# A change to a kernel

A Trainium2 kernel in Tile. Each change is traced through the code before it is run; then its result is given, and at the end why.

## The inputs

From the reference program:

~~~python
kernel_name = 'mk_gnn_ffn_d1_gnn_r16_9a5b85'
~~~

The reference program's inputs, by name, type and shape:

~~~text
x: float32 [3125, 256]
src: int32 [103125]
dst: int32 [103125]
L0_gnn_W_in: float32 [256, 256]
L0_gnn_b_in: float32 [256]
L0_gnn_W_out: float32 [256, 256]
L0_gnn_b_out: float32 [256]
L0_ffn_gamma: float32 [256]
L0_ffn_beta: float32 [256]
L0_ffn_Wr: float32 [256, 8]
L0_ffn_br: float32 [8]
L0_ffn_W1: float32 [8, 256, 512]
L0_ffn_b1: float32 [8, 512]
L0_ffn_W2: float32 [8, 512, 256]
L0_ffn_b2: float32 [8, 256]
~~~

## The kernel

This version passes the check below. Parts that the changes do not touch are left out, as marked.

~~~python
from contextlib import ExitStack
import concourse.bass as bass
import concourse.tile as tile
from concourse import mybir
from concourse.ap import dram_disjoint_views
from concourse.bass import ds
from concourse.masks import make_identity
from concourse._compat import with_exitstack
F32 = mybir.dt.float32
F16 = mybir.dt.float16
F32R = mybir.dt.float32r
BF16 = mybir.dt.bfloat16
I32 = mybir.dt.int32
# ... lines 14 to 16 left out
AX = mybir.AxisListType
P = 128
N = 3125
D = 256
NT = 25
LAST = N - (NT - 1) * P
HP = P // 2
ORDER = (*range(NT - 2), NT - 1, NT - 2)
NE = 103125
NCH = (NE + P - 1) // P
G = 12
NCP = NCH + G
CG = (NCH + P - 1) // P
CLAST = NCH - (CG - 1) * P
STEPS = 6
NE_X = 8
H = 512
HT = H // P
EPS = 1e-5
W = 16
HALF = 4
NH = NT * P // (W * HALF)
NG = NT * P // W // 2
CK = 5
CAP = CK * P
ROW = CAP + 8
SPAN = ((0, 8), (2, 12), (5, 16), (8, 16), (12, 16))
NEP = NCP * P
S = 5
SEEN = 20
SLOT = 256
ROUNDS = -(-N // SLOT)
ALL = ROUNDS * NE_X
NS = -(-2 * N // SLOT) + NE_X - 1
SOON = 4
NSLOT = 27 - SOON
READY = ((10 - SOON, 5), (16 - SOON, 10), (21 - SOON, 15), (24 - SOON, 20))
LIST = 27 * P
# ... lines 55 to 62 stand in the diff
def bcast(src, n):
    return bass.AP(tensor=src.tensor, offset=src.offset, ap=[[0, P], [1, n]])
def general_diffusion(tc, x, src_pm, dst_pm, dst_cm, w_in, b_in_pm, w_out, b_out_sb, eps_sb, ident, acc):
    nc = tc.nc
    gctx = ExitStack()
    work = gctx.enter_context(tc.tile_pool(name="g_work", bufs=2))
    const = gctx.enter_context(tc.tile_pool(name="g_const", bufs=1))
    dram = gctx.enter_context(tc.tile_pool(name="g_dram", bufs=1, space=bass.MemoryType.DRAM))
    t0 = const.tile([P, NT, D + 1], F32, name="g_t0")
    t1 = const.tile([P, NT, D], F32, name="g_t1")
    inv_deg = const.tile([P, NT], F32, name="g_inv_deg")
    w_in_sb = const.tile([P, 2, D], F32, name="g_w_in")
    nc.sync.dma_start(w_in_sb, w_in.rearrange("(k p) o -> p k o", p=P))
    w_out_sb = const.tile([P, 2, D], F32, name="g_w_out")
    nc.sync.dma_start(w_out_sb, w_out.rearrange("(k p) o -> p k o", p=P))
    adj = dram.tile([NT, P, NT * P], F32, name="g_adj")
    nc.vector.memset(t0[:, :, D:D + 1], 1.0)
    nc.vector.memset(acc[:, NT - 1, :], 0.0)
    for t in range(NT):
        rows = LAST if t == NT - 1 else P
        nc.sync.dma_start(acc[:rows, t, :], x[t * P:t * P + rows, :])
    with tc.tile_pool(name="g_ps_in", bufs=2, space=bass.MemoryType.PSUM) as ps:
        for t in range(NT):
            st = work.tile([P, 6], F32, name="st")
            nc.vector.bn_stats(st, acc[:, t, :])
            m2 = work.tile([P, 2], F32, name="m2")
            nc.vector.bn_aggr(m2, st)
            rs = work.tile([P, 1], F32, name="rs")
            nc.scalar.activation(rs, m2[:, 1:2], AF.Sqrt, bias=eps_sb, scale=1.0)
            nc.vector.reciprocal(rs, rs)
            xn = work.tile([P, D], F32, name="xn")
            nc.vector.tensor_scalar(xn, acc[:, t, :], m2[:, 0:1], rs,
                                    op0=ALU.subtract, op1=ALU.mult)
            pt = ps.tile([P, 2, P], F32, name="pt")
            for k in range(2):
                nc.tensor.transpose(pt[:, k, :], xn[:, k * P:(k + 1) * P], ident)
# ... lines 99 to 114 left out
    with tc.tile_pool(name="g_blocks", bufs=2) as blocks:
        with ExitStack() as build:
            keys = build.enter_context(tc.tile_pool(name="g_keys", bufs=1))
            lim = keys.tile([1, 2 * NT], I32, name="lim")
            with tc.tile_pool(name="g_range", bufs=1) as rng, \
                    tc.tile_pool(name="g_ps_r", bufs=1, space=bass.MemoryType.PSUM) as ps:
                dc = rng.tile([P, CG, P], I32, name="dc")
# ... lines 122 to 128 left out
                for g0, g1, n in ((0, CG - 1, P), (CG - 1, CG, CLAST)):
                    nc.vector.tensor_reduce(lo[:n, g0:g1], dc[:n, g0:g1, :], axis=AX.X, op=ALU.min)
                    nc.vector.tensor_reduce(hi[:n, g0:g1], dc[:n, g0:g1, :], axis=AX.X, op=ALU.max)
                first = rng.tile([P, NT], F32, name="first")
                nc.gpsimd.iota(first, pattern=[[P, NT]], base=0, channel_multiplier=0,
                               allow_small_or_imprecise_dtypes=True)
                after = rng.tile([P, NT], F32, name="after")
                nc.gpsimd.iota(after, pattern=[[P, NT]], base=P, channel_multiplier=0,
                               allow_small_or_imprecise_dtypes=True)
                up = rng.tile([P, CG], F32, name="up")
                nc.gpsimd.iota(up, pattern=[[P, CG]], base=1, channel_multiplier=1,
                               allow_small_or_imprecise_dtypes=True)
                down = rng.tile([P, CG], F32, name="down")
                nc.gpsimd.iota(down, pattern=[[-P, CG]], base=NCH, channel_multiplier=-1,
# ... lines 143 to 145 left out
                for g in range(CG):
                    m = work.tile([P, NT], F32, name="m")
                    nc.vector.tensor_scalar(m, after, lo[:, g:g + 1], None, op0=ALU.is_gt)
# ... lines 149 to 157 left out
                nc.vector.tensor_reduce(top, pe1, axis=AX.X, op=ALU.max)
# ... lines 159 to 166 left out
            with tc.tile_pool(name="g_ints", bufs=1) as ints:
                si = ints.tile([P, NCP], I32, name="si")
                nc.scalar.dma_start(si, src_pm)
                di = ints.tile([P, NCP], I32, name="di")
                nc.scalar.dma_start(di, dst_pm)
                a = ints.tile([P, NCP], I32, name="a")
                b = ints.tile([P, NCP], I32, name="b")
# ... lines 174 to 182 left out
            nc.gpsimd.iota(places, pattern=[[1, NT * P]], base=-(NT * P // 2),
                           channel_multiplier=0, allow_small_or_imprecise_dtypes=True)
            lanes = keys.tile([P, P], F16, name="lanes")
            nc.gpsimd.iota(lanes, pattern=[[1, P]], base=0, channel_multiplier=0,
# ... lines 187 to 189 left out
            hot = build.enter_context(tc.tile_pool(name="g_hot", bufs=2))
            ps_a = build.enter_context(tc.tile_pool(name="g_ps_a", bufs=1, space=bass.MemoryType.PSUM))
            spans = [(s, min(s + 512, NT * P)) for s in range(0, NT * P, 512)]
            for j in range(NT):
# ... lines 194 to 199 left out
                with tc.For_i(c0, c1, G) as c:
                    key = hot.tile([P, G], F32, name="key")
                    nc.vector.tensor_scalar(key, dhi[:, ds(c, G)], float(j), FAR,
                                            op0=ALU.not_equal, op1=ALU.mult)
                    nc.vector.tensor_add(key, key, kk[:, ds(c, G)])
                    lane = hot.tile([P, G], F32, name="lane")
                    nc.vector.tensor_copy(lane, slo[:, ds(c, G)])
# ... lines 207 to 216 left out
                blk = blocks.tile([P, NT * P], F32, name="blk")
                for n, (s, t) in enumerate(spans):
                    if n % 2:
                        nc.scalar.copy(blk[:, s:t], pa[:, s:t])
                    else:
                        nc.vector.tensor_copy(blk[:, s:t], pa[:, s:t])
                nc.sync.dma_start(adj[j, :, :], blk)
                pd = ps_a.tile([P, D + 1], F32, name="pd")
                for i in range(NT):
                    nc.tensor.matmul(pd, blk[:, i * P:(i + 1) * P], t0[:, i, :],
# ... lines 227 to 232 left out
        with tc.tile_pool(name="g_ps_d", bufs=3, space=bass.MemoryType.PSUM) as ps:
            for step in range(2, STEPS + 1):
                old, new = (t1, t0) if step % 2 == 0 else (t0, t1)
                with tc.For_i(0, NT, 1) as j:
                    blk = blocks.tile([P, NT * P], F32, name="blk")
                    nc.sync.dma_start(blk, adj[ds(j, 1), :, :].rearrange("a p n -> p (a n)"))
                    pd = ps.tile([P, D], F32, name="pd")
                    for i in range(NT):
                        nc.tensor.matmul(pd, blk[:, i * P:(i + 1) * P], old[:, i, :D],
                                         start=(i == 0), stop=(i == NT - 1))
                    deg = work.tile([P, 1], F32, name="deg")
                    nc.vector.tensor_copy(deg, inv_deg[:, ds(j, 1)])
                    term = work.tile([P, D], F32, name="term")
                    nc.vector.tensor_scalar(term, pd, deg, 1.0 / step, op0=ALU.mult, op1=ALU.mult)
                    if step < STEPS:
                        nc.vector.tensor_copy(new[:, ds(j, 1), :D].rearrange("p a d -> p (a d)"), term)
                    there = acc[:, ds(j, 1), :].rearrange("p a d -> p (a d)")
# ... lines 250 to 272 left out
):
    nc = tc.nc
    const = ctx.enter_context(tc.tile_pool(name="const", bufs=1))
    work = ctx.enter_context(tc.tile_pool(name="work", bufs=2))
    dram = ctx.enter_context(tc.tile_pool(name="dram", bufs=1, space=bass.MemoryType.DRAM))
# ... lines 278 to 280 left out
    keys = build.enter_context(tc.tile_pool(name="keys", bufs=1))
    before = ExitStack()
    prep = before.enter_context(tc.tile_pool(name="prep", bufs=1))
    ps = before.enter_context(tc.tile_pool(name="ps_k", bufs=2, space=bass.MemoryType.PSUM))
    diffuse, evens = ExitStack(), ExitStack()
    t1 = diffuse.enter_context(tc.tile_pool(name="odd", bufs=1, side="right")).tile(
        [P, NT, 2 * D], F32R, name="t1")
    t0 = evens.enter_context(tc.tile_pool(name="even", bufs=1, side="right")).tile(
        [P, NT, 2 * D], F32R, name="t0")
    intro = ExitStack()
    given = intro.enter_context(tc.tile_pool(name="given", bufs=1, side="right"))
    acc = const.tile([P, NT, D], F32, name="acc")
    nc.vector.memset(acc[:, NT - 1, :], 0.0)
    first_i = prep.tile([NG, NCH], I32, name="first_i")
    di = prep.tile([P, NCP], I32, name="di")
# ... lines 296 to 298 left out
    si = prep.tile([P, NCP], I32, name="si")
# ... lines 300 to 319 left out
    big = const.tile([1, 1], I32, name="big")
# ... lines 321 to 336 left out
    nc.gpsimd.iota(steps, pattern=[[1, count], [0, 2]], base=0, channel_multiplier=0,
# ... lines 338 to 340 left out
    for k, (a, b) in enumerate(SPAN):
# ... lines 342 to 347 left out
    for n, v in enumerate(cuts):
        nc.vector.memset(below_t[:, n:n + 1], 0.5 - v)
    sign_of = keys.tile([P, len(tests)], F32, name="sign_of")
    for n, (_, _, v) in enumerate(tests):
        nc.vector.memset(sign_of[:, n:n + 1], v)
    low = keys.tile([NG, 2], F32, name="low")
    nc.gpsimd.iota(low, pattern=[[NG * W, 2]], base=0, channel_multiplier=W,
# ... lines 355 to 358 left out
    nc.gpsimd.iota(digits, pattern=[[8, 2], [1, 8]], base=0, channel_multiplier=0,
                   allow_small_or_imprecise_dtypes=True)
    of_i = keys.tile([NG, 2, 2], I32, name="of_i")
    nc.gpsimd.iota(of_i[:, 0, :], pattern=[[NG, 2]], base=0, channel_multiplier=1)
# ... lines 363 to 367 left out
    nc.gpsimd.iota(upto, pattern=[[1, NT]], base=0, channel_multiplier=0,
                   allow_small_or_imprecise_dtypes=True)
    eighth = keys.tile([NG, 2, 8], F16, name="eighth")
    nc.vector.tensor_tensor(eighth, upto[:, None, :8].to_broadcast([NG, 2, 8]),
                            of[:, 0, :, None].to_broadcast([NG, 2, 8]), op=ALU.is_equal)
# ... lines 373 to 376 left out
    nc.vector.tensor_tensor(twice, upto[:, None, :8].to_broadcast([NG, 2, 8]),
                            again[:, 0, :, None].to_broadcast([NG, 2, 8]), op=ALU.is_equal)
    nc.vector.tensor_tensor(twice, twice, again[:, 1, :, None].to_broadcast([NG, 2, 8]), op=ALU.mult)
    nc.vector.tensor_add(eighth, eighth, twice)
    in_tile = keys.tile([NG, 2, NT], F16, name="in_tile")
    nc.vector.tensor_tensor(in_tile, upto[:, None, :].to_broadcast([NG, 2, NT]),
                            of[:, 1, :, None].to_broadcast([NG, 2, NT]), op=ALU.is_equal)
# ... lines 384 to 388 left out
    lane_i = prep.tile([P, NCP], I32, name="lane_i")
# ... lines 390 to 394 left out
    none = prep.tile([P, ends], F16, name="none")
    nc.vector.tensor_scalar(none, si[:, NCP - ends:], 0.0, 2048.0, op0=ALU.is_lt, op1=ALU.mult)
    nc.vector.tensor_add(part[:, 2, NCP - ends:], part[:, 2, NCP - ends:], none)
# ... lines 398 to 420 left out
    row_i = prep.tile([NG, 2, P], I32, name="row_i")
    for g in range(2):
        nc.gpsimd.indirect_dma_start(
            row_i[:, g, :], None, dst_cm,
            bass.IndirectOffsetOnAxis(ap=chunk_i[:, g:g + 1], axis=0))
# ... lines 426 to 430 left out
    nc.vector.scalar_tensor_tensor(start_i, chunk, float(P), within, op0=ALU.mult, op1=ALU.add)
# ... lines 432 to 435 left out
    for g in range(2):
        nc.gpsimd.indirect_dma_start(
            rec[:, g, :, :].rearrange("p n v -> p (n v)"), None, edges,
            bass.IndirectOffsetOnAxis(ap=start_i[:, g:g + 1], axis=0))
# ... lines 440 to 469 left out
    nc.vector.tensor_tensor(deg_at, deg_h[:, :, None, :].to_broadcast([NG, 2, 8, W]),
                            eighth[:, :, :, None].to_broadcast([NG, 2, 8, W]), op=ALU.mult)
# ... lines 472 to 500 left out
    hot = build.enter_context(tc.tile_pool(name="hot", bufs=2, reuse_waits="tile"))
    build.enter_context(tc.tile_pool(name="gap", bufs=1)).tile([P, 128], mybir.dt.uint8, name="gap")
    blocks = build.enter_context(tc.tile_pool(name="blocks", bufs=2, reuse_waits="tile"))
    ps_a = build.enter_context(tc.tile_pool(name="ps_a", bufs=2, space=bass.MemoryType.PSUM,
                                            reuse_waits="tile"))
    proj = intro.enter_context(tc.tile_pool(name="proj", bufs=1, side="right"))
    ps_o = intro.enter_context(tc.tile_pool(name="ps_o", bufs=1, space=bass.MemoryType.PSUM, side="right"))
    ps_t = intro.enter_context(tc.tile_pool(name="ps_t", bufs=2, space=bass.MemoryType.PSUM, side="right"))
# ... lines 509 to 557 left out
    ps_1 = build.enter_context(tc.tile_pool(name="ps_1", bufs=2, space=bass.MemoryType.PSUM,
                                            reuse_waits="tile"))
    ps_b = build.enter_context(tc.tile_pool(name="ps_b", bufs=1, space=bass.MemoryType.PSUM,
# ... lines 561 to 568 left out
    def checked():
        nc.vector.tensor_mul(found, found, sign_of)
        nc.vector.tensor_reduce(bad[:, 2:3], found, axis=AX.X, op=ALU.add)
# ... lines 572 to 574 left out
        nc.vector.tensor_reduce(bad1, bad, axis=AX.X, op=ALU.add)
# ... lines 576 to 578 left out
        nc.vector.tensor_reduce(bad2, pb[:1, :P], axis=AX.X, op=ALU.add)
        nc.vector.tensor_scalar(big, bad2, 0.5, None, op0=ALU.is_gt)
    def build_tile(j):
        blk = blocks.tile([P, NT * P], F32R, name="blk")
        by_dst = blk.rearrange("p (i q) -> p q i", q=P)
        for h in (2 * j, 2 * j + 1):
            if h * HALF * W >= N:
                half = blk.rearrange("p (i q) -> p i q", q=P)
                nc.vector.tensor_copy(half[:, :, HP:], half[:, :, :HP].bitcast(F32))
# ... lines 588 to 590 left out
            nc.vector.tensor_tensor(
                left.rearrange("p k a l u -> p (k a) l u"),
                steps[:, None, :P, :].to_broadcast([P, nl, P, 2]),
                lane[:, h, :, :].rearrange("p k (a u) -> p (k a) u", u=2)[:, :, None, :]
                .to_broadcast([P, nl, P, 2]), op=ALU.is_equal)
            right = []
            for k, (a, b) in enumerate(SPAN):
                m = (b - a) * NT
                r = hot.tile([P, HALF // 2, m, 2], BF16, name=f"right{k}")
                nc.vector.tensor_tensor(
                    r, steps[:, None, :m, :].to_broadcast([P, HALF // 2, m, 2]),
                    place[:, h, k, :].rearrange("p (a u) -> p a u", u=2)[:, :, None, :]
                    .to_broadcast([P, HALF // 2, m, 2]), op=ALU.is_equal)
                right.append(r)
            for a in range(HALF // 2):
                n = 2 * h + a
                pa = (ps_b if j > 1 and n % 3 == 2 else ps_a).tile([P, 2, 512], F32, name="pa")
                for u in range(2):
                    for k, (lo, hi) in enumerate(SPAN):
                        nc.tensor.matmul(pa[:, u, lo * NT:hi * NT], left[:, k, a, :, u],
                                         right[k][:, a, :, u], start=(k == 0), stop=(k == CK - 1),
                                         skip_group_check=True)
                q = ((h % 2) * HALF + 2 * a) * W
                nc.scalar.copy(
                    by_dst[:, q:q + 2 * W, :].rearrange("p (u q) i -> p u q i", u=2),
                    pa[:, :, :W * NT].rearrange("p u (q i) -> p u q i", i=NT))
        full = (NT - 1) * P
        nc.sync.dma_start(blk[HP:, full:].bitcast(F32), blk[:HP, full:].bitcast(F32))
        stored.append(nc.sync.dma_start(adj[j], blk.bitcast(F32)))
        return blk
    def finish(j, pd, step, new):
        inv = inv_deg[:, step - 1, j:j + 1]
        low = work.tile([P, D], F32, name="low")
        lows.append(nc.scalar.activation(low, pd[:, D:], AF.Copy, scale=inv))
        term = work.tile([P, D], F32, name="term")
        put = nc.vector.scalar_tensor_tensor(term, pd[:, :D], inv, low, op0=ALU.mult, op1=ALU.add)
        if new is not None and j < NT - 1:
            split(new[:, j, :], term)
        elif new is not None:
            stack(new, term, step == 1)
        if step > 1:
            put = nc.vector.tensor_add(acc[:, j, :], acc[:, j, :], term)
        return put
    lows = []
    def add_late(j, t, bias):
        term = early.tile([P, D], F32, name="early")
        part = t[:, j, :].bitcast(F32)
        nc.vector.tensor_add(term, part[:, :D], part[:, D:])
        if bias:
            nc.vector.tensor_add(term, term, b_out_sb)
# ... lines 641 to 662 stand in the diff
    blk = build_tile(0)
    for j in range(NT):
        if 2 <= j < 12:
            n = 2 * YK // 10
# ... lines 667 to 675 stand in the diff
            n = D if i == NT - 1 else 2 * D
            nc.tensor.matmul(pd[:, :n], blk[:, i * P:(i + 1) * P], t0[:, i, :n],
                             start=(i == 0), stop=(i == NT - 2), skip_group_check=True)
        last = finish(j, pd, 1, t1)
        if 8 <= j < 8 + len(tests):
            check_spans(j - 8)
        elif j == 8 + len(tests):
            checked()
        blk = ahead
    build.close()
    best = const.tile([P, NT, 8], F32, name="best")
    who = const.tile([P, NT, 8], U32, name="who")
    g0 = const.tile([P, NT], F32, name="g0")
    g1 = const.tile([P, NT], F32, name="g1")
    sched = const.tile([1, 2, NS], I32, name="sched")
    rare = const.tile([1, 1], I32, name="rare")
    used = const.tile([1, NE_X], I32, name="used")
    roots, placed = [], []
    def make_router(kept, stack, soon):
        const2 = kept.enter_context(tc.tile_pool(name="const2", bufs=1, side="right"))
        gp = kept.enter_context(tc.tile_pool(name="table", bufs=1, side="right"))
        rows_pool = stack.enter_context(tc.tile_pool(name="rows", bufs=2, side="right"))
        ps = stack.enter_context(tc.tile_pool(name="ps_o", bufs=1, space=bass.MemoryType.PSUM))
        ps_r = ps
        work2 = stack.enter_context(tc.tile_pool(name="work2", bufs=2))
        state = {}
        gamma_sb = const2.tile([P, D], F32, name="gamma_sb")
        nc.scalar.dma_start(gamma_sb, bcast(gamma, D))
        beta_sb = const2.tile([P, D], F32, name="beta_sb")
        nc.scalar.dma_start(beta_sb, bcast(beta, D))
        wr_sb = const2.tile([P, 2, NE_X], F32, name="wr_sb")
        nc.scalar.dma_start(wr_sb, wr.rearrange("(k p) e -> p k e", p=P))
        br_sb = const2.tile([P, NE_X], F32, name="br_sb")
        nc.scalar.dma_start(br_sb, bcast(br, NE_X))
        eps_eps = const2.tile([P, 1], F32, name="eps_eps")
        nc.vector.memset(eps_eps, EPS * EPS)
        lane_f = const2.tile([P, 1], F32, name="lane_f")
        nc.gpsimd.iota(lane_f, pattern=[[0, 1]], base=0, channel_multiplier=1,
                       allow_small_or_imprecise_dtypes=True)
        row_f = const2.tile([P, P], F32, name="row_f")
        nc.gpsimd.iota(row_f, pattern=[[1, P]], base=0, channel_multiplier=0,
                       allow_small_or_imprecise_dtypes=True)
        before = const2.tile([P, P], BF16, name="before")
        nc.vector.tensor_scalar(before, row_f, lane_f, None, op0=ALU.is_gt)
        after = const2.tile([P, P], F32, name="after")
        nc.vector.tensor_scalar(after, row_f, lane_f, None, op0=ALU.is_lt)
        ones_b = const2.tile([P, P], BF16, name="ones_b")
        nc.vector.memset(ones_b, 1.0)
        ids = const2.tile([P, NE_X], F32, name="ids")
        nc.gpsimd.iota(ids, pattern=[[1, NE_X]], base=0, channel_multiplier=0,
                       allow_small_or_imprecise_dtypes=True)
        lists = const2.tile([P, NE_X], F32, name="lists")
        nc.gpsimd.iota(lists, pattern=[[LIST, NE_X]], base=0, channel_multiplier=0,
                       allow_small_or_imprecise_dtypes=True)
        node = const2.tile([P, NT, 2], I32, name="node")
        nc.gpsimd.iota(node, pattern=[[1, NT], [YK, 2]], base=0, channel_multiplier=NT)
# ... lines 732 to 734 left out
        nc.gpsimd.iota(aside, pattern=[[P, 2]], base=NULL + 2 * SLOT, channel_multiplier=1,
# ... lines 736 to 738 left out
        one_i = gp.tile([ALL, 2], I32, name="one_i")
        nc.gpsimd.iota(one_i, pattern=[[0, 2]], base=0, channel_multiplier=1)
        nc.vector.tensor_scalar(one_i[:, 0:1], one_i[:, 0:1], 3, None, op0=ALU.arith_shift_right)
        nc.vector.tensor_scalar(one_i[:, 1:2], one_i[:, 1:2], NE_X - 1, None, op0=ALU.bitwise_and)
        from_row = gp.tile([ALL, 1], F32, name="from_row")
        nc.vector.tensor_scalar(from_row, one_i[:, 0:1], float(SLOT), None, op0=ALU.mult)
        piece = gp.tile([ALL, 3], F32, name="piece")
        nc.vector.memset(piece, 1.0)
        nc.vector.tensor_copy(piece[:, 1:2], one_i[:, 1:2])
        nc.vector.tensor_scalar(piece[:, 0:1], piece[:, 1:2], float(LIST), None, op0=ALU.mult)
        nc.vector.tensor_add(piece[:, 0:1], piece[:, 0:1], from_row)
        spare = gp.tile([1, NS], F32, name="spare")
        nc.vector.memset(spare, -float(NULL))
        nc.vector.memset(spare[:, NSLOT - 1:NSLOT], -float(NULL + SLOT))
        ours = gp.tile([ALL, NE_X], F32, name="ours")
        nc.vector.tensor_scalar(ours, ids[:ALL], piece[:, 1:2], None, op0=ALU.is_equal)
        row_of = gp.tile([ALL, ROUNDS, NE_X], F32, name="row_of")
        nc.gpsimd.iota(row_of, pattern=[[SLOT, ROUNDS], [0, NE_X]], base=0, channel_multiplier=0,
                       allow_small_or_imprecise_dtypes=True)
        turn = gp.tile([ALL, NS], F32, name="turn")
        nc.gpsimd.iota(turn, pattern=[[1, NS]], base=0, channel_multiplier=0,
                       allow_small_or_imprecise_dtypes=True)
        counts = const2.tile([P, NT // S + 1, NE_X], BF16, name="counts")
        nc.vector.memset(counts[:, 0, :], 0.0)
        done = const2.tile([ALL, SOON], F32, name="done")
# ... lines 764 to 766 left out
        def route(t):
            s = t % S
            if s == 0:
                state["xg"] = rows_pool.tile([P, S, 2, DX], F32, name="xg")
                nc.gpsimd.tensor_copy(
                    state["xg"][:, :, :, D:].bitcast(I32).rearrange("p s k a -> p s (k a)"), node[:, t:t + S, :])
            xg = state["xg"]
# ... lines 774 to 790 left out
            pl = ps_r.tile([P, NE_X], F32, name="pl")
            for k in range(2):
                nc.tensor.matmul(pl, xt[:, k, :], wr_sb[:, k, :], start=(k == 0), stop=(k == 1))
            lg = work2.tile([P, NE_X], F32, name="lg")
            nc.vector.tensor_add(lg, pl, br_sb)
            nc.vector.max(best[:, t, :], lg)
            nc.vector.max_index(who[:, t, :], best[:, t, :], lg)
            if s < S - 1:
                return
            g = t - s
            whof = work2.tile([P, S, 2], F32, name="whof")
            nc.vector.tensor_copy(whof, who[:, g:g + S, :2])
            eq = work2.tile([P, S, 2, NE_X], F32, name="eq")
            nc.vector.tensor_tensor(eq, ids[:, None, None, :].to_broadcast([P, S, 2, NE_X]),
                                    whof[:, :, :, None].to_broadcast([P, S, 2, NE_X]),
# ... lines 806 to 808 left out
            both = work2.tile([P, S, NE_X], BF16, name="both")
            nc.vector.tensor_add(both, eq[:, :, 0, :], eq[:, :, 1, :])
            so_far = counts[:, g // S, :]
            pp = ps_r.tile([P, S, NE_X], F32, name="pl")
            nc.tensor.matmul(pp, before, both, start=True, stop=False, skip_group_check=True)
            nc.tensor.matmul(pp, ones_b, so_far[:, None, :].to_broadcast([P, S, NE_X]),
                             start=False, stop=False, skip_group_check=True)
            for q in range(S - 1):
                nc.tensor.matmul(pp[:, q + 1:, :], ones_b,
                                 both[:, q:q + 1, :].to_broadcast([P, S - 1 - q, NE_X]),
                                 start=False, stop=(q == S - 2), skip_group_check=True)
            here = work2.tile([P, NE_X], F32, name="here")
            nc.vector.tensor_reduce(here, both.rearrange("p s e -> p e s"), axis=AX.X, op=ALU.add)
            nc.vector.tensor_add(routed, routed, here)
            nc.vector.tensor_copy(counts[:, g // S + 1, :], routed)
            if soon and t == SEEN - 1:
                ps1 = ps_r.tile([ALL, SOON], F32, name="pl")
                nc.tensor.matmul(ps1, ones_b[:, :ALL], counts[:, g // S + 1, :SOON], start=True, stop=True)
                nc.vector.tensor_scalar(done, ps1, float(SLOT), 2.0, op0=ALU.is_ge, op1=ALU.mult)
            at_row = work2.tile([P, S, NE_X], F32, name="at_row")
            nc.vector.tensor_tensor(at_row, pp, lists[:, None, :].to_broadcast([P, S, NE_X]),
                                    op=ALU.add)
            nc.vector.tensor_tensor(eq, eq, at_row[:, :, None, :].to_broadcast([P, S, 2, NE_X]),
                                    op=ALU.mult)
            to_f = work2.tile([P, S, 2], F32, name="to_f")
            nc.vector.tensor_reduce(to_f, eq, axis=AX.X, op=ALU.add)
            if t == NT - 1:
                nc.vector.tensor_add(to_f[:, s, :], to_f[:, s, :], aside)
            to = work2.tile([P, S, 2], U32, name="to")
            nc.vector.tensor_copy(to, to_f)
            for q in range(S):
                for k in range(2):
                    placed.append(nc.gpsimd.indirect_dma_start(
                        xs_at[2 * (g + q) + k],
                        bass.IndirectOffsetOnAxis(ap=to[:, q, k:k + 1], axis=0),
                        xg[:, q, k, :], None))
        def lists_end():
# ... lines 846 to 853 stand in the diff
            nc.vector.reciprocal(per, per)
            nc.vector.tensor_tensor(ahead, row_of, per[:, None, :].to_broadcast([ALL, ROUNDS, NE_X]),
                                    op=ALU.mult)
            nc.vector.tensor_add(ahead[:, 0, :SOON], ahead[:, 0, :SOON], done)
            ahead = ahead.rearrange("p k e -> p (k e)")
            junk = gp.tile([ALL, ALL], F32, name="junk")
            mine = gp.tile([ALL, 1], F32, name="mine")
            nc.vector.scalar_tensor_tensor(junk, ahead, 1.0, ident[:ALL, :ALL], op0=ALU.mult, op1=ALU.mult,
                                           accum_out=mine)
            less = gp.tile([ALL, 2], F32, name="less")
            nc.vector.tensor_scalar(junk, ahead, mine, None, op0=ALU.is_lt, op1=ALU.add,
                                    accum_out=less[:, 0:1])
            nc.vector.scalar_tensor_tensor(junk, ahead, mine, after[:ALL, :ALL], op0=ALU.is_equal,
                                           op1=ALU.mult, accum_out=less[:, 1:2])
            none = gp.tile([ALL, 1], F32, name="none")
            nc.vector.tensor_scalar(none, mine, 1.0, 1000.0, op0=ALU.is_ge, op1=ALU.mult)
            rank = gp.tile([ALL, 1], F32, name="rank")
            nc.vector.scalar_tensor_tensor(rank, less[:, 0:1], less[:, 1:2], none, op0=ALU.add,
                                           op1=ALU.add)
            hit = gp.tile([ALL, NS], F32, name="hit")
            nc.vector.tensor_scalar(hit, turn, rank, None, op0=ALU.is_equal)
            pq = ps_r.tile([1, 3, NS], F32, name="pl")
            for n in range(3):
                nc.tensor.matmul(pq[:, n, :], piece[:, n:n + 1], hit, start=True, stop=True)
            nothing = gp.tile([1, NS], F32, name="nothing")
# ... lines 879 to 899 stand in the diff
                "p (n e) -> p n e", e=NE_X)
            nc.tensor.matmul(pg, ones_b[:, :ALL], counts[:, 1:1 + len(READY), :], start=True, stop=True)
            sooner = gp.tile([ALL, len(READY), NE_X], F32, name="sooner")
            nc.vector.tensor_tensor(sooner, pg, ours[:, None, :].to_broadcast([ALL, len(READY), NE_X]),
                                    op=ALU.mult)
            upto = gp.tile([ALL, len(READY)], F32, name="upto")
            nc.vector.tensor_reduce(upto, sooner, axis=AX.X, op=ALU.add)
            late = gp.tile([ALL, len(READY) + 1], BF16, name="late")
            there = gp.tile([ALL, 1], F32, name="there")
            nc.vector.tensor_scalar(there, mine, 1.0, None, op0=ALU.is_lt)
            for n, (i, _) in enumerate((*READY, (NSLOT, NT))):
                if n < len(READY):
                    nc.vector.tensor_scalar(upto[:, n:n + 1], upto[:, n:n + 1], from_row, there,
                                            op0=ALU.is_gt, op1=ALU.mult)
                nc.vector.scalar_tensor_tensor(
                    late[:, n:n + 1], rank, float(i), upto[:, n:n + 1] if n < len(READY) else there,
                    op0=ALU.is_ge, op1=ALU.mult)
            po = ps_x.tile([P, 2, SLOT], F32, name="px")[:1, 0, :len(READY) + 1]
            nc.tensor.matmul(po, ones_b[:ALL, 0:1], late, start=True, stop=True)
# ... lines 919 to 924 stand in the diff
            nc.scalar.activation(g1, g1, AF.Exp)
# ... lines 926 to 932 stand in the diff
            got = sums.tile([P, b - a, D], F32, name=f"got{k}_{a}")
            on[k].dma_start(got, ys[k * YK:(k + 1) * YK, :].rearrange("(p t) d -> p t d", t=NT)[:, a:b, :])
            both.append(got)
        return both
    def summed(both, a, t, on):
        m, (one, two) = rows(t), both
        nc.vector.scalar_tensor_tensor(one[:m, t - a, :], one[:m, t - a, :], g0[:m, t:t + 1],
                                       acc[:m, t, :], op0=ALU.mult, op1=ALU.add)
        nc.vector.scalar_tensor_tensor(one[:m, t - a, :], two[:m, t - a, :], g1[:m, t:t + 1],
                                       one[:m, t - a, :], op0=ALU.mult, op1=ALU.add)
        on.dma_start(out[t * P:t * P + m, :], one[:m, t - a, :])
    units = []
    def stages(ffn, deep, ps_x, ps_h, ps_y, few=None, some=8):
        def turned(got):
            px = ps_x.tile([P, 2, SLOT], F32, name="px")
            for h in range(2):
                for k in range(2):
                    nc.tensor.transpose(px[:, k, h * P:(h + 1) * P], got[0][:, h, k * P:(k + 1) * P], ident)
            xt = ffn.tile([P, 2, SLOT], F32, name="xt", bufs=few)
            nc.vector.tensor_copy(xt, px)
            return xt
        def hidden(got, xt):
            ht = ffn.tile([P, HT, SLOT], F32, name="ht", bufs=few)
            for q in range(HT):
                ph = ps_h.tile([P, SLOT], F32, name="ph")
                for k in range(2):
                    p = nc.tensor.matmul(ph, got[1][:, k, q * P:(q + 1) * P], xt[:, k, :],
                                         start=(k == 0), stop=(k == 1))
                units[:] = p, nc.scalar.activation(ht[:, q, :], ph, AF.Gelu, bias=got[3][:, q:q + 1],
                                                   scale=1.0)
            return ht
        def results(i, got, ht):
            for h in range(2):
                py = ps_y.tile([P, D], F32, name="py")
                for q in range(HT):
                    nc.tensor.matmul(py, ht[:, q, h * P:(h + 1) * P], got[2][:, q, :],
                                     start=(q == 0), stop=(q == HT - 1))
                y = deep.tile([P, D], F32, name="y", bufs=some)
                put = nc.vector.tensor_add(y, py, got[4])
                nc.gpsimd.indirect_dma_start(
                    ys_at[2 * i + h],
                    bass.IndirectOffsetOnAxis(ap=got[0][:, h, D:].bitcast(U32), axis=0), y, None)
            return put
        return turned, hidden, results
    def soon_rows(pool):
        got = []
        for e in range(SOON):
            xr = pool.tile([P, 2, DX], F32, name="xr", bufs=SOON)
            nc.sync.dma_start(xr, xs[e * LIST:e * LIST + SLOT, :].rearrange("(h p) d -> p h d", p=P))
# ... lines 982 to 998 left out
    def experts(a, b, sums=None):
        with tc.tile_pool(name="deep", bufs=5, reuse_waits="tile") as deep, \
                tc.tile_pool(name="ffn", bufs=3, reuse_waits="tile") as ffn, \
                tc.tile_pool(name="ps_x", bufs=2, space=bass.MemoryType.PSUM, reuse_waits="tile") as ps_x, \
                tc.tile_pool(name="ps_h", bufs=3, space=bass.MemoryType.PSUM, reuse_waits="tile") as ps_h, \
                tc.tile_pool(name="ps_y", bufs=3, space=bass.MemoryType.PSUM, reuse_waits="tile") as ps_y:
            turned, hidden, results = stages(ffn, deep, ps_x, ps_h, ps_y)
            def load(i):
                r = nc.values_load(sched[0:1, 0, i:i + 1], engines=[mybir.EngineType.SP],
                                   min_val=0, max_val=NULL + SLOT)
                e = nc.values_load(sched[0:1, 1, i:i + 1], engines=[mybir.EngineType.SP],
                                   min_val=0, max_val=NE_X - 1)
                xr = deep.tile([P, 2, DX], F32, name="xr")
                nc.sync.dma_start(xr, xs[ds(r, SLOT), :].rearrange("(h p) d -> p h d", p=P))
                w1_sb = ffn.tile([P, 2, H], F32, name="w1_sb")
                nc.sync.dma_start(w1_sb, w1[ds(e, 1)].rearrange("a (k p) h -> p (a k) h", p=P))
                w2_sb = ffn.tile([P, HT, D], F32, name="w2_sb")
                nc.sync.dma_start(w2_sb, w2[ds(e, 1)].rearrange("a (q p) d -> p (a q) d", p=P))
                b1_sb = ffn.tile([P, HT], F32, name="b1_sb")
                nc.sync.dma_start(b1_sb, b1[:, ds(e * HT, HT)])
                b2_sb = ffn.tile([P, D], F32, name="b2_sb")
                d = nc.sync.dma_start(b2_sb, b2[ds(e, 1), :].to_broadcast([P, D]))
                return xr, w1_sb, w2_sb, b1_sb, b2_sb, d.ins
            gone, left = 0, []
            got = [load(i) for i in range(a, min(a + 2, b))]
            xt = turned(got[0])
            for i in range(a, b):
                if i + 2 < b:
                    got.append(load(i + 2))
                for n, t in READY if sums else ():
                    if i == n:
                        with tc.issue_after(got[-1][-1]):
                            both = results_of(sums, gone, t)
                        left += [(both, gone, q) for q in range(gone, t)]
                        gone = t
                ht = hidden(got[0], xt)
                if i + 1 < b:
                    xt = turned(got[1])
                y = results(min(i, NSLOT), got[0], ht)
                got = got[1:]
                if sums and i in (1, 2):
                    with tc.issue_after(y.ins), tc.issue_after(units[-1].ins), tc.issue_after(units[-2].ins):
                        guards(ps_x) if i == 1 else gates()
                if i not in [n for n, _ in READY]:
                    with tc.issue_after(y.ins), tc.issue_after(got[-1][-1] if got else y.ins):
                        for one in left[:2]:
                            summed(*one, nc.sync)
                    left = left[2:]
            if sums:
                for one in left:
                    summed(*one, nc.sync)
                for q, r in ((gone, gone + 2), (gone + 2, NT)):
                    both = results_of(sums, q, r, (nc.sync, nc.scalar))
                    for t in range(q, r):
                        summed(both, q, t, nc.scalar if t % 2 else nc.sync)
    steps = ExitStack()
    early = steps.enter_context(tc.tile_pool(name="early", bufs=1))
    ps_d = steps.enter_context(tc.tile_pool(name="ps_d", bufs=2, space=bass.MemoryType.PSUM,
                                              reuse_waits="tile"))
    blocks = steps.enter_context(tc.tile_pool(name="blocks2", bufs=4, reuse_waits="tile"))
    for step in range(2, STEPS + 1):
        old, new = (t1, t0) if step % 2 == 0 else (t0, t1)
# ... lines 1061 to 1067 stand in the diff
        for j in range(NT):
            blk = blocks.tile([P, NT * P], F32R, name="blk")
            block = nc.sync.dma_start(blk.bitcast(F32), adj[j])
            if step == STEPS and j == NT - 1:
                with tc.issue_after(block.ins):
# ... lines 1073 to 1080 stand in the diff
                with tc.issue_after(last.ins):
                    add_late(j, new, step == 2)
            pd = ps_d.tile([P, 2 * D], F32, name="pd")
            for n, i in enumerate(ORDER):
                m = D if i == NT - 1 else 2 * D
                put = nc.tensor.matmul(pd[:, :m], blk[:, i * P:(i + 1) * P], old[:, i, :m],
                                       start=(i == 0), stop=(i == NT - 2), skip_group_check=True)
                if step == STEPS and j and n == 19:
                    with tc.issue_after(put.ins):
# ... lines 1090 to 1096 stand in the diff
        xt = turned(got[0])
        for e in range(SOON):
            ht = hidden(got[e], xt)
            if e + 1 < SOON:
                xt = turned(got[e + 1])
# ... lines 1102 to 1108 stand in the diff
    with tc.tile_pool(name="sum", bufs=1, side="right", reuse_waits="tile") as sums:
        experts(0, NSLOT, sums)
    kept.close()
    diffuse.close()
    with tc.If(nc.values_load(rare[0:1, 0:1], min_val=0, max_val=1) > 0):
        with tc.If(nc.values_load(big[0:1, 0:1], min_val=0, max_val=1) > 0):
            general_diffusion(tc, x, src_pm, dst_pm, dst_cm, w_in, b_in_pm, w_out, b_out_sb, eps_sb,
                              ident, acc)
            with tc.tile_pool(name="seen", bufs=1) as once:
# ... lines 1118 to 1131 stand in the diff
        with tc.tile_pool(name="sum2", bufs=1) as sums:
            for a in range(0, NT, S):
                both = results_of(sums, a, a + S)
                for t in range(a, a + S):
                    summed(both, a, t, nc.sync)
def kernel(**inputs):
    import numpy as _np
    import concourse.bacc as _bacc
    import concourse.tile as _tile
    from concourse import mybir as _mybir
    from concourse.bass_utils import run_bass_kernel_spmd as _run
    a = {k: _np.asarray(v) for k, v in inputs.items()}
    src, dst = a["src"], a["dst"]
    full = NCP * P - NE
    given = {
        "x": a["x"],
        "src_pm": _np.pad(src, (0, full), constant_values=-1).reshape(NCP, P).T,
        "dst_pm": _np.pad(dst, (0, full), mode="edge").reshape(NCP, P).T,
        "dst_cm": _np.pad(dst, (0, NCH * P - NE), mode="edge").reshape(NCH, P),
        "w_in": a["L0_gnn_W_in"].T,
        "b_in": a["L0_gnn_b_in"],
        "w_out": a["L0_gnn_W_out"].T,
        "b_out": a["L0_gnn_b_out"],
        "gamma": a["L0_ffn_gamma"],
        "beta": a["L0_ffn_beta"],
        "wr": a["L0_ffn_Wr"],
        "br": a["L0_ffn_br"],
        "w1": a["L0_ffn_W1"],
        "b1": a["L0_ffn_b1"].reshape(NE_X * HT, P).T,
        "w2": a["L0_ffn_W2"],
        "b2": a["L0_ffn_b2"],
    }
    nc = _bacc.Bacc("TRN2", target_bir_lowering=False, num_devices=1)
    arrays, args = {}, []
    for name, v in given.items():
        v = _np.ascontiguousarray(v)
# ... lines 1168 to 1175 left out
~~~

## The check

Each version is built for the chip and then run in the instruction-level simulator with its race detector on. The run must end, and the outputs must be finite and agree with the reference within bounds. A version can fail by a data race, a semaphore race, a deadlock, NaN or inf, wrong values, a read of memory that it has not written, or a refusal by the build. The simulator fills memory that was never written with NaN and refuses most reads of bytes that still belong to an earlier tile. Tile gives a tile its slot at its first write; tiles of one tag take their slots in the order in which the code first writes them, while other ready work may be reordered; a deadlock over slots is found when the kernel is built.

## Change 1, to the kernel above

~~~diff
--- before.py
+++ after.py
@@ -55,8 +55,8 @@
 NULL = NE_X * LIST
 XROWS = NULL + 3 * SLOT
 YK = NT * P
-PADS = NE_X + 2 + SOON
-YROWS = 2 * YK + PADS * SLOT
+YROWS = 2 * YK + (NE_X + 2) * SLOT
+CLEAR = 6
 DX = D + 1
 MID = 1562.0
 FAR = 8192.0
@@ -641,22 +641,18 @@
         nc.vector.tensor_add(acc[:, j, :], acc[:, j, :], term)
     xs = nc.dram_tensor("xs", (XROWS, DX), F32, kind="Internal").ap()
     ys = nc.dram_tensor("ys", (YROWS, D), F32, kind="Internal").ap()
-    xs_at = dram_disjoint_views(xs, 2 * NT + NE_X + 1 + SOON)
+    xs_at = dram_disjoint_views(xs, 2 * NT + NE_X)
     ys_at = dram_disjoint_views(ys, 2 * (NS + SOON))
     idle = build.enter_context(tc.tile_pool(name="idle", bufs=1, side="right"))
-    def pad_piece(n):
-        row = idle_rows[n % 2]
-        nc.gpsimd.iota(row[:, :, D:].bitcast(I32), pattern=[[P, 2], [1, 1]], base=2 * YK + n * SLOT,
-                       channel_multiplier=1)
-        if n < NE_X + 2:
-            to = xs_at[2 * NT + NE_X][NULL + (n - NE_X) * SLOT:NULL + (n - NE_X + 1) * SLOT, :]
-        else:
-            e = n - NE_X - 2
-            to = xs_at[2 * NT + NE_X + 1 + e][e * LIST:e * LIST + SLOT, :]
-        nc.sync.dma_start(to.rearrange("(h p) d -> p h d", p=P), row)
     idle_rows = [idle.tile([P, 2, DX], F32, name=f"row{n}") for n in range(2)]
     for row in idle_rows:
         nc.vector.memset(row, 0.0)
+    def pad_index(row, e):
+        nc.gpsimd.iota(row[:, :, D:].bitcast(I32), pattern=[[1, 2], [1, 1]], base=2 * YK + e * SLOT,
+                       channel_multiplier=2)
+    def padded_rows(row, a, n):
+        nc.sync.dma_start(xs[a:a + n * SLOT, :].rearrange("(k p h) d -> p k (h d)", p=P, h=2),
+                          row.rearrange("p h d -> p (h d)")[:, None, :].to_broadcast([P, n, 2 * DX]))
     nought = idle.tile([P, D], F32, name="nought")
     nc.vector.memset(nought, 0.0)
     stored = []
@@ -667,9 +663,18 @@
             with tc.issue_after(stored[-1].ins):
                 nc.sync.dma_start(ys[(j - 2) * n:(j - 1) * n, :].rearrange("(a p) d -> p a d", p=P),
                                   nought[:, None, :].to_broadcast([P, n // P, D]))
-        elif 12 <= j < 12 + PADS - NE_X:
+        if j >= NT - 2 * NE_X - 2:
+            e, half = divmod(j - NT + 2 * NE_X + 2, 2)
+            row = idle_rows[e % 2]
             with tc.issue_after(stored[-1].ins):
-                pad_piece(NE_X + j - 12)
+                if e == NE_X:
+                    row = idle_rows[half]
+                    pad_index(row, e + half)
+                    padded_rows(row, NULL + half * SLOT, 1)
+                else:
+                    if half == 0:
+                        pad_index(row, e)
+                    padded_rows(row, e * LIST + half * (CLEAR // 2) * SLOT, CLEAR // 2)
         ahead = build_tile(j + 1) if j + 1 < NT else None
         pd = ps_1.tile([P, 2 * D], F32, name="pd")
         for i in ORDER:
@@ -846,8 +851,6 @@
             so_far = counts[:, NT // S, :]
             pb = ps_r.tile([ALL, NE_X], F32, name="pl")
             nc.tensor.matmul(pb, ones_b[:, :ALL], so_far, start=True, stop=True)
-            pn = ps_r.tile([1, NE_X], F32, name="pl")
-            nc.tensor.matmul(pn, ones_b[:, 0:1], so_far, start=True, stop=True)
             ahead = gp.tile([ALL, ROUNDS, NE_X], F32, name="ahead")
             per = gp.tile([ALL, NE_X], F32, name="per")
             nc.vector.tensor_scalar(per, pb, 1.0, None, op0=ALU.max)
@@ -879,21 +882,19 @@
             nc.vector.scalar_tensor_tensor(nothing, pq[:, 2, :], 1.0, spare, op0=ALU.subtract, op1=ALU.mult)
             nc.vector.tensor_tensor(sched[:, 0, :], pq[:, 0, :], nothing, op=ALU.add)
             nc.vector.tensor_copy(sched[:, 1, :], pq[:, 1, :])
+            state["rank"] = rank, mine, none
+        def padded(pad, pn):
+            nc.tensor.matmul(pn, ones_b[:, 0:1], counts[:, NT // S, :], start=True, stop=True)
             nc.vector.tensor_copy(used, pn)
-            state["rank"] = rank, mine, none
-        def padding(pad):
-            for h, some in enumerate(pad):
-                n = NE_X // len(pad)
-                nc.vector.memset(some, 0.0)
-                nc.gpsimd.iota(some[:, :, :, D:].bitcast(I32), pattern=[[SLOT, n], [1, 2], [1, 1]],
-                               base=2 * YK + h * n * SLOT, channel_multiplier=2)
-        def padded(pad):
+            nc.vector.memset(pad, 0.0)
+            nc.gpsimd.iota(pad[:, :, :, D:].bitcast(I32), pattern=[[SLOT, NE_X], [1, 2], [1, 1]],
+                           base=2 * YK, channel_multiplier=2)
             for e in range(NE_X):
                 n = nc.values_load(used[0:1, e:e + 1], engines=[mybir.EngineType.SP],
                                    min_val=0, max_val=N)
                 nc.sync.dma_start(
                     xs_at[2 * NT + e][ds(n + e * LIST, SLOT), :].rearrange("(p h) d -> p h d", p=P),
-                    pad[e * len(pad) // NE_X][:, e % (NE_X // len(pad))])
+                    pad[:, e])
         def guards(ps_x):
             rank, mine, none = state["rank"]
             pg = ps_x.tile([P, 2, SLOT], F32, name="px")[:ALL, 0, :len(READY) * NE_X].rearrange(
@@ -919,6 +920,12 @@
             most = gp.tile([1, 1], F32, name="most")
             nc.vector.tensor_reduce(most, po, axis=AX.X, op=ALU.max)
             nc.vector.tensor_scalar(most, most, 0.5, None, op0=ALU.is_gt)
+            pn = ps_x.tile([P, 2, SLOT], F32, name="px")[:1, 0, :NE_X]
+            nc.tensor.matmul(pn, ones_b[:, 0:1], counts[:, NT // S, :], start=True, stop=True)
+            over = gp.tile([1, 1], F32, name="over")
+            nc.vector.tensor_reduce(over, pn, axis=AX.X, op=ALU.max)
+            nc.vector.tensor_scalar(over, over, CLEAR * SLOT + 0.5, None, op0=ALU.is_gt)
+            nc.vector.tensor_tensor(big, big, over, op=ALU.max)
             nc.vector.tensor_tensor(rare, most, big, op=ALU.max)
         def gates():
             nc.vector.tensor_sub(g1, best[:, :, 1], best[:, :, 0])
@@ -926,7 +933,7 @@
             nc.vector.tensor_scalar(g0, g1, 1.0, None, op0=ALU.add)
             nc.vector.reciprocal(g0, g0)
             nc.vector.tensor_mul(g1, g1, g0)
-        return route, lists_end, padding, padded, guards, gates
+        return route, lists_end, padded, guards, gates
     def results_of(sums, a, b, on=(nc.sync, nc.sync)):
         both = []
         for k in range(2):
@@ -1061,7 +1068,7 @@
         if step == STEPS:
             evens.close()
             kept, router, sooner = ExitStack(), ExitStack(), ExitStack()
-            route, lists_end, padding, padded, guards, gates = make_router(kept, router, True)
+            route, lists_end, padded, guards, gates = make_router(kept, router, True)
             pool = sooner.enter_context(tc.tile_pool(name="soon", bufs=2, side="right"))
             ps_s = sooner.enter_context(tc.tile_pool(name="ps_s", bufs=1, space=bass.MemoryType.PSUM, side="right"))
             ps_2 = sooner.enter_context(tc.tile_pool(name="ps_2", bufs=2, space=bass.MemoryType.PSUM, side="right"))
@@ -1073,8 +1080,6 @@
                     got = soon_rows(pool)
                     for e in range(2):
                         soon_weights(pool, got, e)
-                pad = [blocks.tile([P, NT * P], F32R, name="blk").bitcast(F32)[:, :NE_X * DX]
-                       .rearrange("p (e h d) -> p e h d", h=2, d=DX) for h in range(2)]
                 with tc.issue_after(got[1][-1].ins):
                     soon_weights(blocks.tile([P, NT * P], F32R, name="blk").bitcast(F32), got, 2)
             if step < 4:
@@ -1090,7 +1095,6 @@
                         route(j - 1)
             last = finish(j, pd, step, new if step < STEPS else None)
     route(NT - 1)
-    padding(pad)
     lists_end()
     turned, hidden, results = stages(pool, pool, ps_s, ps_2, ps_s, 1, 8)
     with tc.issue_after(put.ins), tc.issue_after(roots[-1].ins), tc.issue_after(placed[-1].ins):
@@ -1102,7 +1106,6 @@
             results(NS + e, got[e], ht)
             if e == 0:
                 soon_weights(pool, got, 3)
-                padded(pad)
     sooner.close()
     router.close()
     steps.close()
@@ -1118,14 +1121,15 @@
                 seen = once.tile([1, D], F32, name="seen")
                 nc.sync.dma_start(seen, ys[0:1, :])
             with ExitStack() as router:
-                route, lists_end, padding, padded, guards, gates = make_router(router, router, False)
-                pad = [router.enter_context(tc.tile_pool(name="pad", bufs=1)).tile(
-                    [P, NE_X, 2, DX], F32, name="pad")]
-                padding(pad)
+                route, lists_end, padded, guards, gates = make_router(router, router, False)
+                pad = router.enter_context(tc.tile_pool(name="pad", bufs=1)).tile(
+                    [P, NE_X, 2, DX], F32, name="pad")
+                pn = router.enter_context(tc.tile_pool(name="ps_n", bufs=1, space=bass.MemoryType.PSUM)).tile(
+                    [1, NE_X], F32, name="pn")
                 for t in range(NT):
                     route(t)
                 lists_end()
-                padded(pad)
+                padded(pad, pn)
                 gates()
             experts(0, NSLOT)
         experts(NSLOT, NS)
~~~

### Trace

**Step 1. The hunks.**
1. `PADS` goes. `YROWS` becomes `2 * YK + (NE_X + 2) * SLOT`. `CLEAR = 6` is new.
2. `xs_at` shrinks to `2 * NT + NE_X` views. `pad_piece` becomes `pad_index` (GpSimd iota into `idle_rows`) and `padded_rows` (SP DMA into base `xs`).
3. The tile loop issues these pads for `j >= NT - 2 * NE_X - 2`.
4. `lists_end` loses `pn`, one PSUM tile of tag `pl`.
5. `padding` is folded into `padded(pad, pn)`, and `used` is written there.
6. `guards` gains a third `px` tile, `over`, and an update of `big`.
7. The return tuple and its unpacking lose `padding`.
8. Two `blk` pad tiles go, as do the `padding(pad)` and `padded(pad)` calls on the main path.
9. The general path makes `pad` and a PSUM tile `pn`.

**Step 2. Loop indices of the pads.** NT=25 and NE_X=8, so pads start at j=7.
- j=7 gives e=0, half=0: iota into row0, then rows 0..767 of list 0.
- j=8 gives e=0, half=1: no iota, rows 768..1535.
- j=15 gives e=4, half=0, row0, rows from 4*3456.
- j=22 gives e=7, half=1.
- j=23 gives e=8, half=0: row0, index block 8, rows NULL..NULL+255.
- j=24 uses row1, index block 9, rows NULL+256..NULL+511.

All ten pad blocks are covered. The scheduler's spare rows are `-float(NULL)` and `-float(NULL + SLOT)`, so nothing needs a block past 9. The largest index is 2*YK + 9*256 + 255, which is the last row of the new `YROWS`. That bound closes exactly.

**Step 3. Do the shapes and index values agree?** `xs[a:a + n * SLOT, :]` as `(k p h) d -> p k (h d)` is [128, 3, 514] for n=3, with h and d contiguous. The source is [128, 514] broadcast to [128, 3, 514]. A source may repeat by the Trainium skill's page on DMA; the destination names each element once. SBUF partitions come from dim 0.

The iota gives partition p, element h the value base + 2p + h. DRAM row a + 256k + 2p + h thus carries base + (row mod 256). A slot starts at a multiple of 256 within its list, so the pads of one partial slot have distinct destinations. Data columns are zero from `nc.vector.memset(row, 0.0)`.

**Step 4. Can an iota overwrite a row whose DMA still reads it?** Row0 is rewritten at j=11 after DMAs at j=7 and 8. Both accesses name the same tile, and Tile waits on the earlier reader. Row1 at j=24 follows its readers at j=21 and 22 likewise.

The edge `tc.issue_after(stored[-1].ins)` puts the SP DMA behind an already issued adj store. The GpSimd iota is on another engine and gets no edge from it, so no cycle forms. At `build.close()` the idle slots are released only after their DMA readers.

**Step 5. Are prefill and scatter ordered?** This matters most, since `route` scatters over the prefilled rows. The prefill writes base `xs`; the scatters write `xs_at[2 * (g + q) + k]`. If a view were unrelated to its base, a late prefill could erase tokens.

The kernel needs the base/view relation elsewhere: `soon_rows` and `load` read base `xs` after view scatters, and the `nought` DMAs write base `ys` before scatters into `ys_at`. The new writes have that second form. The helper's body is not printed, but these uses are only meaningful if a base access conflicts with every view. Former pads of the soon slots went through sibling views; the new ones stand on the stronger relation.

Are view indices still in range? Scatter uses 0..49 and `padded` uses 50..57, out of 58.

**Step 6. Trash rows: may two unordered writers meet?** A soon slot with fewer than 256 rows at tile 20 would write pads into block e, and the later last slot of expert e writes the same block through another `ys_at` view. Formerly the soon pads had their own blocks.

For this to occur, one of experts 0..3 needs fewer than 256 entries among the first 20 tiles, about 5120 choices, a mean of 640. It is possible only with skew, and the drawn distribution is not printed. With full soon slots, one partial slot per expert touches its block. Idle slots use blocks 8 and 9 as before. This remains a data-dependent risk.

**Step 7. Lists longer than six slots.** Rows beyond 1536 are not prefilled; a longer list would make its last slot read unwritten bytes before `rare` triggers. The mean list is 781 rows, and an expert would have to be chosen by nearly half the 3125 nodes. The count 27 in `NSLOT = 27 - SOON` suggests about 3.4 slots per expert. A second skew risk, not shown to happen.

**Step 8. The addition to `guards`.** Tag `px` has two buffers. The order is the next `turned`, `pg`, `po`, `pn`, then a later `turned`. `pn` needs the slot of `pg`, which is released by the `sooner` multiply on VectorE; that read stands before `po` and has no need of `pn`. The following `turned` takes `po`'s slot after the `most` reduce. No cycle.

The matmul takes bf16 [128,1] and [128,8] into [1,8], with start=True in its own bank. `counts` and `ones_b` are in `const2`, held until `kept.close()`. Per-partition counts are at most 25, since a node picks two different experts, and are exact in bf16.

The reduce gives [1,1]; `is_gt` against 1536.5 is 0 or 1. `big` is written in `checked()`, long before; the max with an fp32 operand is the same int/fp32 mix as the line setting `rare`. VectorE has one PSUM input in the reduce and none afterwards. `over` costs a few bytes, and the main path drops two large tiles.

**Step 9. Removed blocks.** `used` has no main-path reader now; `padded` writes it from `pn` before `values_load`. Nothing in the printed tail waits on the vanished pad DMAs. `blocks2` loses two tiles of tag `blk`, so the single weights tile follows the last block in a pool of four, easing slot pressure.

**Step 10. General path.** `pn` is one extra PSUM bank after `steps.close()`, where only the router's banks are open. `pad` is memset and then indexed before its DMAs. The greatest pad end is 3125+256=3381, below LIST. The path is not taken unless `rare` and `big` are set.

**Step 11. Weighing.** No fault is certain on balanced lists. The two skew cases in steps 6 and 7 need an uneven router. The riskiest new access is the prefill into base `xs` against the scatters, closed by the base/view tracking that the `ys` zero fill also rests on. The forecast is a pass.

Verdict before the run: it passes the check (chance of passing: 82 in 100).

### Result

The version passed the check.

## Why change 1 passed

A near version failed with a data race:

~~~text
RaceCondition: Single-core race (core 0)
WRITE(ys) without proper synchronization with prior op WRITE(ys) that updates DMASW1_49 to 192, but this WRITE only waited on DMASW1_49 >= 176. Both are SDMA packets (numbered per (queue, engine) ring, over the whole run, in the order their producers registered them): prior is packet #89 on SWDGE queue 0 (qPoolDynamic) engine 8; current is packet #91 on SWDGE queue 0 (qPoolDynamic) engine 8: same ring (engine 8), but no packet from #89 up to (not including) #91 carries DMB or WB, and a bit on the later packet itself orders nothing before it. Remedy: DMB or WB on the earlier packet (or one betw [cut]
[cut]
~~~

From that version to this one (the hunks that bear on the fault; 2 others are left out):

~~~diff
--- before.py
+++ after.py
@@ -56,5 +56,5 @@
 XROWS = NULL + 3 * SLOT
 YK = NT * P
-YROWS = 2 * YK + SLOT
+YROWS = 2 * YK + (NE_X + 2) * SLOT
 CLEAR = 6
 DX = D + 1
@@ -645,11 +645,13 @@
     ys_at = dram_disjoint_views(ys, 2 * (NS + SOON))
     idle = build.enter_context(tc.tile_pool(name="idle", bufs=1, side="right"))
-    pad_rows = idle.tile([P, 2, DX], F32, name="pad_rows")
-    nc.vector.memset(pad_rows, 0.0)
-    nc.gpsimd.iota(pad_rows[:, :, D:].bitcast(I32), pattern=[[1, 2], [1, 1]], base=2 * YK,
-                   channel_multiplier=2)
-    def padded_rows(a, n):
+    idle_rows = [idle.tile([P, 2, DX], F32, name=f"row{n}") for n in range(2)]
+    for row in idle_rows:
+        nc.vector.memset(row, 0.0)
+    def pad_index(row, e):
+        nc.gpsimd.iota(row[:, :, D:].bitcast(I32), pattern=[[1, 2], [1, 1]], base=2 * YK + e * SLOT,
+                       channel_multiplier=2)
+    def padded_rows(row, a, n):
         nc.sync.dma_start(xs[a:a + n * SLOT, :].rearrange("(k p h) d -> p k (h d)", p=P, h=2),
-                          pad_rows.rearrange("p h d -> p (h d)")[:, None, :].to_broadcast([P, n, 2 * DX]))
+                          row.rearrange("p h d -> p (h d)")[:, None, :].to_broadcast([P, n, 2 * DX]))
     nought = idle.tile([P, D], F32, name="nought")
     nc.vector.memset(nought, 0.0)
@@ -662,10 +664,16 @@
                 nc.sync.dma_start(ys[(j - 2) * n:(j - 1) * n, :].rearrange("(a p) d -> p a d", p=P),
                                   nought[:, None, :].to_broadcast([P, n // P, D]))
-        if 2 <= j < 2 + 2 * NE_X:
+        if j >= NT - 2 * NE_X - 2:
+            e, half = divmod(j - NT + 2 * NE_X + 2, 2)
+            row = idle_rows[e % 2]
             with tc.issue_after(stored[-1].ins):
-                padded_rows((j - 2) // 2 * LIST + (j - 2) % 2 * (CLEAR // 2) * SLOT, CLEAR // 2)
-        elif j == 2 + 2 * NE_X:
-            with tc.issue_after(stored[-1].ins):
-                padded_rows(NULL, 2)
+                if e == NE_X:
+                    row = idle_rows[half]
+                    pad_index(row, e + half)
+                    padded_rows(row, NULL + half * SLOT, 1)
+                else:
+                    if half == 0:
+                        pad_index(row, e)
+                    padded_rows(row, e * LIST + half * (CLEAR // 2) * SLOT, CLEAR // 2)
         ahead = build_tile(j + 1) if j + 1 < NT else None
         pd = ps_1.tile([P, 2 * D], F32, name="pd")
~~~

The rule comes from the message: two writes of the same `ys` bytes need a wait or a barrier bit (DMB or WB) between them, even on one ring. The DMA skill page agrees that order within one queue does not mean an earlier write has landed.

The weak place was the trash rows. Each slot scatters through its own view, `ys_at[2 * i + h]`, so Tile does not order one slot against another. In the near version every pad row carried an index in the single block at `base=2 * YK`, and `YROWS` had room for only that block. Two partial or idle slots therefore wrote the same rows. The message shows two SWDGE writes of `ys` on engine 8, where the later waited for 176 and needed 192. The pair is likely two slots' scatters.

Here `base=2 * YK + e * SLOT` gives each expert its own block, and `pad_index(row, e + half)` gives the idle slots blocks 8 and 9. Full soon slots carry no pads, so one partial slot per expert remains. At least 25 pieces exist and four are done early, so 21 or more fill the 23 slots. At most slots 21 and 22 idle, and `spare` sends them to different blocks. Later slots share one pair of views, by `min(i, NSLOT)`.

On a chip. No chip run of this version is shown, and a pass in the simulator leaves that open.

The trace in hindsight. Steps 3 and 6 decided it: distinct indices within a slot and one partial slot per expert.

Step 3 is false in "base + (row mod 256)". LIST is 3456, or 13.5 × 256, so in odd lists the row must be counted from `e * LIST`; row 3456 carries offset 0, not 128.

Step 6 leaves "blocks 8 and 9 as before" uncounted; the bound of two idle slots carries it.

Step 5 rested on the unprinted `dram_disjoint_views` and guessed from other uses. The pass settles for the simulator that the base prefill and the view scatters are ordered. The skew doubts of steps 6 and 7, a soon slot under 256 rows and a list over 1536, remain in the passing version for other inputs; not run.

To carry over. When padding rows are scattered to trash rows through views declared disjoint, count the slots that can carry padding, idle ones included, and check that no two through different views share a trash row.
